# A change to a kernel

A Trainium2 kernel in raw Bass. Each change is traced through the code before it is run; then its result is given, and at the end why.

## The inputs

The reference program's inputs, by name, type and shape:

~~~text
L0_attn_x: float32 [4, 1024, 256]
L0_attn_W_xproj: float32 [130, 256]
L0_attn_dt_bias: float32 [2]
L0_attn_A_log: float32 [2]
L0_attn_D: float32 [2]
L0_ffn_w1: float32 [256, 1024]
L0_ffn_b1: float32 [1024]
L0_ffn_w2: float32 [1024, 256]
L0_ffn_b2: float32 [256]
L1_attn_Wqkv: float32 [256, 768]
L1_attn_bqkv: float32 [768]
L1_attn_Wout: float32 [256, 256]
L1_attn_bout: float32 [256]
L1_attn_omega: float32 [2, 16, 16, 32]
L1_attn_quad_nodes: float32 [2]
L1_attn_quad_weights: float32 [2]
L1_ffn_router_w: float32 [8, 256]
L1_ffn_expert_bias: float32 [8]
L1_ffn_w1: float32 [8, 512, 256]
L1_ffn_w3: float32 [8, 512, 256]
L1_ffn_w2: float32 [8, 256, 512]
L1_ffn_sw1: float32 [2, 512, 256]
L1_ffn_sw3: float32 [2, 512, 256]
L1_ffn_sw2: float32 [2, 256, 512]
~~~

## The kernel

This version passes the check below. Parts that the changes do not touch are left out, as marked.

~~~python
from contextlib import ExitStack
import numpy as np
import concourse.bass as bass
from concourse import mybir
F32 = mybir.dt.float32
I32 = mybir.dt.int32
ALU = mybir.AluOpType
ACT = mybir.ActivationFunctionType
AX = mybir.AxisListType
P = 128
BATCH, SEQ, D = 4, 1024, 256
KD = D // P
CHUNK = 128
STEPS = SEQ // CHUNK
TOK = BATCH * CHUNK
# ... lines 16 to 19 left out
PAIRS = HEADS1 // 2
VP = 32
EXPERTS, SHARED, TOPK, HID = 8, 2, 2, 512
HM = HID // P
F32R = mybir.dt.float32r
WCOLS = 2 * KD * HID + HM * D
W1AT, W3AT, W2AT = 0, KD * HID, 2 * KD * HID
TILES = STEPS * BATCH
SLOT = 256
EC = 1024
GROUPS = (TILES * P * TOPK - EXPERTS) // SLOT + EXPERTS
SLOTS = GROUPS * SLOT
PARTS = ((0, 0), (0, 1), (1, 0))
ZERO_DMAS = 13
XW = D + 4
# ... lines 35 to 37 left out
def prime(eng, sems):
    for sem in sems:
        eng.sem_inc(sem, PRIMED)
class Chain:
    def __init__(self, eng, sem, per_turn):
        self.eng, self.sem, self.per_turn, self.base, self.n = eng, sem, per_turn, 0, 0
# ... lines 44 to 47 left out
    def mark(self, ins):
        ins.then_inc(self.sem, 1)
        self.n += 1
    def wait(self):
        self.eng.wait_ge(self.sem, self.base + self.n)
# ... lines 53 to 56 left out
    ve = chain.eng
# ... lines 58 to 68 left out
def wait(eng, sem, value):
    if not isinstance(value, int) or value > 0:
        eng.wait_ge(sem, value)
# ... lines 72 to 86 left out
KB = 1024
# ... lines 88 to 93 left out
XHL_AT = XR_AT + 2 * BATCH * XW * 4
AFTER_XHL = XHL_AT + 2 * 2 * KD * TOK * 4
ZZ_AT = RAW_AT - 2 * BATCH * D * 4
XTS_AT = 28 * KB + 64
# ... lines 98 to 106 left out
    def at(name, shape, offset, dt=F32):
# ... lines 108 to 114 left out
class Ahead:
    def __init__(self, nc, ctx, base):
        def at(name, shape, offset, dt=F32):
            return nc.alloc_sbuf_tensor_at("s_" + name, shape, dt, offset=base + offset)
        def sem(name):
            return ctx.enter_context(nc.semaphore("s_" + name))
# ... lines 121 to 123 left out
        self.xts = at("xts", [P, 2, KD, TOK], XTS_AT, F32R)
# ... lines 125 to 129 left out
        self.sq = at("sq", [P, BATCH, 2 * D], SQ_AT)
        self.whl = at("whl", [P, 2, SHARED, WCOLS], WHL_AT, F32R)
        self.tri = at("tri", [P, P], TRI_AT)
        self.xr = at("xr", [P, 2, BATCH, XW], XR_AT)
# ... lines 134 to 141 stand in the diff
    wq = e[:, 0:at].rearrange("p (t k n) -> p t k n", t=2, k=KD)
    wo = e[:, at:at + 2 * KD * D].rearrange("p (t k n) -> p t k n", t=2, k=KD)
    om = e[:, at + 2 * KD * D:].rearrange("p (t k n) -> p t k n", t=2, k=PAIRS)
    return wq, wo, om
def phase_mixer(nc, x, xt, w, per_head, masks, w1, b1, w2, b2, later, ident, x2, xg, zeros_done, arow, drow,
                ps, ids, rows_out, x2_stored, later_rows, early, x0, x0_in, fc, nodes, weights, wqkv, wout, bqkv, omega, ahead):
    NB = BATCH * HEADS0
# ... lines 149 to 152 left out
    with ExitStack() as ctx:
        at, sb = placed(nc, ahead.base, "b_", [[AFTER_BQ, ZZ_AT], [RAW_AT, XHL_AT], [AFTER_XHL, nc.sbuf_usable_end - ahead.base]])
        held = []
        def sem(name):
            held.append(nc.alloc_semaphore(name="b_" + name))
            return held[-1]
        w1s = sb("w1", [P, 2, KD, MT * P], F32R)
        w2s = sb("w2", [P, 2, MT, D], F32R)
        xhl = sb("xhl", [P, 2, 2, KD, TOK], F32R)
# ... lines 162 to 189 left out
        xts = at("xts", [P, 2, KD, TOK], XTS_AT)
# ... lines 191 to 197 left out
        sums = at("sums", [P, NB * P], XHL_AT + 4 * KB)
        after = at("after", [P, NB * P], SQ_AT)
# ... lines 200 to 209 left out
        Y, ST, BC, BR, H, O = 0, 2, 3, 0, 4, 6
        G, T = (1, 3), (2, 0)
# ... lines 212 to 220 left out
        s = {n: sem(n) for n in names if n != "stored"}
        s["stored"] = x2_stored
        xt_in = [sem(f"xt_in{k}") for k in range(2)]
        first_in = [sem(f"first_in{n}") for n in range(STEPS)]
        xr_in = [sem(f"xr_in{k}") for k in range(2)]
# ... lines 226 to 263 left out
        def _(sp):
# ... lines 265 to 273 left out
            def store_sums(part):
                lo, hi = NB * parts[part].start, NB * parts[part].stop
                sp.wait_ge(s["rows_out"], 2 * part + 1)
                sp.dma_start(arow.rearrange("c (n l) -> (c n) l", l=P)[lo:hi], turned_rows[0:hi - lo, part, 0]).then_inc(s["rows_stored"], 16)
                sp.wait_ge(s["rows_stored"], 32 * part + 16)
            def store_growth(part):
                lo, hi = NB * parts[part].start, NB * parts[part].stop
                sp.wait_ge(s["rows_out"], 2 * part + 2)
                sp.dma_start(drow.rearrange("c f (n l) -> (c f n) l", l=P)[lo:hi], turned_rows[0:hi - lo, part, 1]).then_inc(s["rows_stored"], 16)
# ... lines 283 to 301 left out
            def body(i, k):
                more = has_ssd(i) and (not isinstance(i, int) or i + 2 < STEPS)
                if more:
                    sp.wait_ge(s["bc_done"], i + 1)
                    sp.wait_ge(s["proj"], 2)
                    sp.dma_start(xts[:, k], xt[i + 2]).then_inc(xt_in[k], 16)
# ... lines 308 to 337 left out
        def _(gp):
# ... lines 339 to 355 left out
            def body(i, k):
# ... lines 357 to 360 left out
                for m in range(MT):
                    if has_ffn(i):
# ... lines 363 to 365 left out
                        gp.tensor_tensor(hhl[:, m % 4, 1], h[:, m % 4], hhl[:, m % 4, 0].bitcast(F32), ALU.subtract).then_inc(s["hlo_ready"], 1)
# ... lines 367 to 370 left out
                    if m == 4 and has_ssd(i):
                        gp.wait_ge(s["x1_ready"], i + 1)
                        wait(gp, "z_ready", i - 1)
# ... lines 374 to 377 left out
        def _(pe):
# ... lines 379 to 391 left out
            def rows_of(i, k):
# ... lines 393 to 397 left out
                wait(pe, "xlo_ready", 2 * i)
# ... lines 399 to 416 left out
            def turn(i, kd):
# ... lines 418 to 426 left out
                mm.then_inc(s["turned"], 1)
            def up(i, k, m):
                if m == 0:
                    pe.wait_ge(s["xhi_ready"], 2 * (i + 1))
                    pe.wait_ge(s["xlo_ready"], 2 * (i + 1))
                wait(pe, "h_ready", MT * i + m - 1)
                for q in range(3 * KD):
                    kd, (wp, xp) = q // 3, PARTS[q % 3]
                    mm = pe.matmul(ps[:, H + m % 2, :], w1s[:, wp, kd, m * P:(m + 1) * P], xhl[:, k, xp, kd, :],
                                   start=q == 0, stop=q == 3 * KD - 1)
                mm.then_inc(s["h_done"], 1)
            def down(i, m):
# ... lines 439 to 443 left out
                for b in range(BATCH):
                    lo = (b % 2) * D
# ... lines 446 to 659 left out
        def _(ve):
# ... lines 661 to 751 left out
            def new_state(i):
                ve.wait_ge(s["st_done"], i + 1)
                for b in range(HALF):
                    for hd in range(HEADS0):
                        lo = b * D + hd * HEADDIM0
# ... lines 757 to 786 left out
            def low(i, k, kd):
                ve.wait_ge(s["xhi_ready"], 2 * i + kd + 1)
                ve.tensor_tensor(xhl[:, k, 1, kd, :], ps[:, T[kd], :], xhl[:, k, 0, kd, :].bitcast(F32), ALU.subtract).then_inc(s["xlo_ready"], 1)
# ... lines 790 to 903 left out
def phase_attention(nc, x2, bout, masks, x3, routed_w, wlo, ps, ids, rows_out, x2_stored, x3_stored, early, x0, fc, ahead, shared_w):
    with ExitStack() as ctx:
        at, sb = placed(nc, ahead.base, "c_", [[WHL_AT + 8 * KB, WHL_AT + 24 * KB], [WHL_AT + 32 * KB, WHL_AT + 48 * KB],
                                               [AFTER_XHL, nc.sbuf_usable_end - ahead.base], [AFTER_BQ, ZZ_AT + BATCH * D * 4]])
        def sem(name):
            return ctx.enter_context(nc.semaphore("c_" + name))
# ... lines 910 to 913 left out
        xts, qkt, nrm, nrmi, bq, qk, sq = ahead.xts, ahead.qkt, ahead.nrm, ahead.nrmi, ahead.bq, ahead.qk, ahead.sq
# ... lines 915 to 937 left out
        ehi_ready = sem("ehi_ready")
        elo_ready = sem("elo_ready")
# ... lines 940 to 944 left out
        s = {n: sem(n) for n in names if n != "stored"}
# ... lines 946 to 948 left out
        FB, SC, KT, OB, X = 0, 2, 4, 5, 6
        SU = 2 * P
        LAST = STEPS - 1
        PAIRS_ALL = PAIRS * STEPS
# ... lines 953 to 967 left out
        def last_rows(i):
            return isinstance(i, int) and i == STEPS
# ... lines 970 to 1046 left out
        def _(gp):
            def split_expert_weights(i, chunks):
                for c in chunks:
# ... lines 1050 to 1054 left out
                    gp.tensor_tensor(elo[:], eraw[:, k], ehi[:].bitcast(F32), ALU.subtract).then_inc(elo_ready, 1)
# ... lines 1056 to 1115 left out
        def _(pe):
# ... lines 1117 to 1121 left out
            def x_step(i, name, a, n):
                step = step_of(i, name, a)
                xp = x_bank(i, name, a)
# ... lines 1125 to 1159 left out
                else:
                    for h in range(2):
                        b = 2 * a + h
                        mm = split3(ps[:, xp, h * D:(h + 1) * D], lambda p, kd: ctxt[:, p, kd, b * P:(b + 1) * P],
# ... lines 1164 to 1168 left out
            def features(i, t):
# ... lines 1170 to 1175 left out
                for c, (lp, rp) in enumerate(PARTS):
# ... lines 1177 to 1181 left out
            def scores(n, u):
                pe.wait_ge(s["exp_done"], 2 * (n + 1))
                wait(pe, "mask_done", n)
                for b in range(BATCH):
                    for h in range(2):
                        cols, f = slice(b * P, (b + 1) * P), slice(FD * h, FD * (h + 1))
                        mm = pe.matmul(ps[:, SC + h, cols], kf[f, u % 4, cols], qf[f, u % 4, cols], start=True, stop=True)
# ... lines 1189 to 1194 left out
            def context(i, n, u):
                if u == 0:
                    pe.wait_ge(s["x_free"], x_index(i, "FV", 1) + 1)
                pe.wait_ge(s["mask_done"], n + 1)
# ... lines 1199 to 1218 left out
            def turn_shared_rows():
                pe.wait_ge(ahead.x_in[0], 16)
                pe.wait_ge(s["clip_done"], PAIRS_ALL)
# ... lines 1222 to 1224 left out
                mm.then_inc(ahead.turned, 1)
            def body(i):
                for t in range(PAIRS):
# ... lines 1228 to 1232 left out
                        turn_keys(*pair(i, t, 1))
                    x_steps(i, t, B_)
                    if pair(i, t, 2) is not None:
                        context(i, *pair(i, t, 2))
# ... lines 1237 to 1243 stand in the diff
                for _, _, name, a, n, h in x_at(i, t, point):
                    if name in HI:
                        act.wait_ge(s["x_done"], n + 1)
                        dst = {"FT": xts, "FN": qkt, "BC": ctxt}[name][:, 0, a, :]
                        act.activation(dst, ps[:, x_bank(i, name, a), :], ACT.Copy).then_inc(s["x_hi"], 1)
            def exponentials(n, u):
                act.wait_ge(s["clip_done"], n + 1)
                wait(act, "pair_done", n - 3)
                for q, (dst, bias) in enumerate(((qf, QBIAS), (kf, KBIAS))):
# ... lines 1253 to 1266 left out
            def shared_high(n):
# ... lines 1268 to 1270 left out
                act.activation(ahead.whl[:, 0, 0, cols], ahead.raw[:, cols], ACT.Copy).then_inc(ahead.raw_hi, 1)
# ... lines 1272 to 1284 left out
            def body(i):
                for t in range(PAIRS):
# ... lines 1287 to 1294 left out
                    if t == 2 and is_step(i - 2) and not last_rows(i):
                        normalise(i - 1)
                    x_high(i, t, C_)
                    if t == 3 and last_rows(i):
# ... lines 1299 to 1312 left out
        def _(ve):
# ... lines 1314 to 1353 left out
            def shared_low(n):
                ve.wait_ge(ahead.raw_hi, n + 1)
                ve.wait_ge(elo_out, 16 * EN)
                cols = slice(n * CC, (n + 1) * CC)
                ve.tensor_tensor(ahead.whl[:, 1, 0, cols], ahead.raw[:, cols], ahead.whl[:, 0, 0, cols].bitcast(F32), ALU.subtract).then_inc(ahead.raw_lo, 1)
            def split_shared_rows():
                ve.wait_ge(ahead.turned, 1)
                ve.wait_ge(s["qn_ready"], 2 * (STEPS - 1))
                ve.tensor_copy(ahead.xhl[:, 0, 0], ps[:, FB:FB + KD, :]).then_inc(ahead.xhi_ready, 1)
                ve.wait_ge(ahead.xhi_ready, 1)
                ve.tensor_tensor(ahead.xhl[:, 0, 1], ps[:, FB:FB + KD, :], ahead.xhl[:, 0, 0].bitcast(F32), ALU.subtract).then_inc(ahead.xlo_ready, 1)
# ... lines 1365 to 1368 left out
            def mask(n, u):
                ve.wait_ge(s["score_done"], n + 1)
                wait(ve, "pair_done", n - 1)
                ve.tensor_tensor(sm[:, u % 2].rearrange("p h b t -> p (h b) t"), ps[:, SC:SC + 2, :].rearrange("p h (b t) -> p (h b) t", t=P),
                                 tri[:].unsqueeze(1).to_broadcast([P, 2 * BATCH, P]), ALU.mult).then_inc(s["mask_done"], 1)
# ... lines 1374 to 1403 left out
            def row_moments(ch):
                ch.wait()
                ch.mark(ve.tensor_tensor(mean, stats[:, :, 1], stats[:, :, 4], ALU.add))
                ch.mark(ve.tensor_tensor(half_, stats[:, :, 1], stats[:, :, 4], ALU.subtract))
# ... lines 1408 to 1432 left out
            def body(i):
# ... lines 1434 to 1438 left out
                for t in range(PAIRS):
# ... lines 1440 to 1462 left out
                    if is_step(i - 2) and t == (2 if last_rows(i) else 1):
                        row_chain(rows, i)
                    if back and t == 7 and not last_rows(i):
                        rows.turn(i - 1)
# ... lines 1467 to 1473 stand in the diff
            with ve.Fori(2, LAST) as i:
                body(i)
            body(LAST)
            body(STEPS)
def phase_shared(nc, x3, x3_stored, xs_stored, ps, ids, rows_out, sw, rw, rb, masks, xs, routed_w, wall, wall_in, pos, pay, tile_expert, tile_expert_f, zeros_done, xg, ahead, shared_hl):
    E = EXPERTS
    with ExitStack() as ctx:
        def sb(name, shape, dt=F32):
            return ctx.enter_context(nc.sbuf_tensor("d_" + name, shape, dt))
        def sem(name):
            return ctx.enter_context(nc.semaphore("d_" + name))
        whl, tri, xr, xhl = ahead.whl, ahead.tri, ahead.xr, ahead.xhl
        fence = sb("fence", [P, (AFTER_XHL - WHL_AT) // 4])
        ones = nc.alloc_sbuf_tensor_at("d_ones", [P, P], F32, offset=ahead.base + ONES_AT)
        xts = sb("xts", [P, KD, TOK])
        act_h = sb("act_h", [P, 2, TOK])
        g = sb("g", [P, 2, TOK])
# ... lines 1491 to 1502 stand in the diff
        block = ctx.enter_context(nc.Block())
        NM = SHARED * HM
        PAIR = STEPS // 2
        LAST = STEPS - 1
        ROWS = 16 * BATCH * TOPK
        T, H, O = 0, 2, 6
        BIG = 3.0e38
        assert W3AT == CC and W2AT == 2 * CC
        whlf = whl[:].rearrange("p t e n -> p t (e n)")
        spare = lambda e, lo, n: wall[:, e, lo:lo + n]
# ... lines 1513 to 1518 left out
        def small(*shape):
# ... lines 1520 to 1522 left out
            lo = used[0]
            used[0] += n
            assert used[0] <= WCOLS
            flat_ = wall[:, 3, lo:lo + n]
# ... lines 1527 to 1547 left out
        def turned(n):
            return xts[:] if n < 2 else kept[:, n - 2]
        @block.sync
        def _(sp):
            def load_rows(n):
                sp.dma_start(rows[:, n - 2], x3[n]).then_inc(rows_in[n - 2], 16)
            def load_expert(e):
                sp.dma_start(wall[:, e], routed_w[:, e]).then_inc(wall_in, 16)
            for dst, src in ((rws, rw), (rbs, rb.partition_broadcast(P)), (ones[:], masks[2])):
                sp.dma_start(dst, src).then_inc(s["consts_in"], 16)
            for n in range(2, STEPS - 2):
# ... lines 1559 to 1570 stand in the diff
            load_expert(7)
            for i in range(LAST):
                k = i % 2
                sp.wait_ge(s["z_ready"], i + 1)
# ... lines 1575 to 1577 left out
                if i == 1:
                    sp.wait_ge(s["xhi_ready"], i + 3)
                    sp.wait_ge(s["routed"], 1)
                    load_expert(3)
                if i == 2:
                    for e in range(SHARED):
                        sp.dma_start(shared_hl[:, e], whl[:, :, e].bitcast(F32)).then_inc(s["kept_out"], 16)
                if i == 3:
                    sp.wait_ge(s["xlo_ready"], i + 3)
                    load_expert(4)
                if i == 4:
                    sp.wait_ge(s["staged"], 2 * ROWS)
                    load_expert(6)
                if i == 5:
                    sp.wait_ge(s["xlo_ready"], LAST)
                    load_expert(5)
# ... lines 1594 to 1597 left out
        def _(gp):
# ... lines 1599 to 1604 left out
            def scatter(i, src, done):
                gp.tensor_copy(src[:, :, D:XW], pay[:, i * BATCH:(i + 1) * BATCH, :]).then_inc(s["paid"], 1)
                gp.wait_ge(s["paid"], n_paid)
# ... lines 1608 to 1611 left out
            for i in (2, 3, 0, 4, 1, 5, 6, 7):
                n_paid += 1
                if i < 2:
                    gp.wait_ge(s["stage_in"], 32)
                    scatter(i, stage[:, i], s["staged"])
# ... lines 1617 to 1619 left out
            gp.wait_ge(s["staged"], 2 * ROWS)
# ... lines 1621 to 1623 left out
        def _(pe):
            def transposes(src):
                for kd in range(KD):
                    for b in range(BATCH):
                        mm = pe.transpose(ps[:, T + kd, b * P:(b + 1) * P], src[:, b, kd * P:(kd + 1) * P], ids[:])
                mm.then_inc(s["turned"], 1)
            def turn_for_logits(n):
                if n < 2:
                    pe.wait_ge(x_in[n], 16)
                else:
                    pe.wait_ge(rows_in[n - 2], 16)
                if n > 0:
                    pe.wait_ge(s["lg_ready"], n)
                transposes(rows_of(n))
            def logits(n):
                pe.wait_ge(s["xt_ready"], n + 1)
                if n == 0:
                    pe.wait_ge(s["consts_in"], 16 * 3)
                xt = turned(n)
                for b in range(BATCH):
                    for kd in range(KD):
                        mm = pe.matmul(ps[:, T + 1, b * E:(b + 1) * E], xt[:, kd, b * P:(b + 1) * P], rws[:, kd, :],
                                       start=kd == 0, stop=kd == KD - 1)
                mm.then_inc(s["logits_done"], 1)
            def sums():
                pe.wait_ge(s["sel_ready"], 1)
                sel = tmp.rearrange("p t e -> p (t e)")
                pe.matmul(ps[:, T, 0:TILES * E], tri[:], sel, start=True, stop=True)
                pe.matmul(ps[:, T + 1, 0:TILES * E], ones[:], sel, start=True, stop=True).then_inc(s["sums_done"], 1)
            def down(i, m, first=False):
                n = NM * i + m
                pe.wait_ge(s["ghi_ready"], n + 1)
                pe.wait_ge(s["glo_ready"], n + 1)
                if m == 0:
                    wait(pe, s["z_ready"], i)
                if first and m % HM == 0:
                    pe.wait_ge(s["raw_lo"], 3 * (m // HM) + 3)
                for b in range(BATCH):
                    for q, (gp_, wp_) in enumerate(PARTS):
                        lo = W2AT + (m % HM) * D
                        mm = pe.matmul(ps[:, O + b // 2, (b % 2) * D:(b % 2 + 1) * D], ghl[:, m % 4, gp_, b * P:(b + 1) * P],
# ... lines 1665 to 1670 stand in the diff
                pe.wait_ge(s["xhi_ready"], i + 1)
                pe.wait_ge(s["xlo_ready"], i + 1)
                for m in range(NM):
                    n = NM * i + m
                    e, tile = m // HM, m % HM
# ... lines 1676 to 1699 stand in the diff
        @block.scalar
        def _(act):
            def high(n):
                act.wait_ge(raw_in[n], 16)
# ... lines 1704 to 1711 stand in the diff
            def body(j, k):
                i = 2 * j + k
                zeroth, first = is_turn(j, k, 0), is_turn(j, k, 1)
                for m in range(NM):
                    n = NM * i + m
# ... lines 1717 to 1729 stand in the diff
            def last_normalise():
                act.wait_ge(s["last_ready"], 1)
                act.wait_ge(x3_stored, PRIMED + 16 * (STEPS - 1))
                for b in range(BATCH):
# ... lines 1734 to 1741 stand in the diff
            V = ve
            ch = Chain(ve, s["own"], 0)
            by_e = lambda ap: ap.unsqueeze(1).to_broadcast([P, TILES, E])
            by_t = lambda ap: ap.unsqueeze(2).to_broadcast([P, TILES, E])
            def low(n):
                ve.wait_ge(s["raw_hi"], n + 1)
                cols = slice(n * CC, (n + 1) * CC)
                V.tensor_tensor(whlf[:, 1, cols], raw[:, cols], whlf[:, 0, cols].bitcast(F32), ALU.subtract).then_inc(s["raw_lo"], 1)
            def split_kept(i, k, src):
                wait(ve, s["h_done"], 2 * NM * (i - 1))
# ... lines 1752 to 1762 stand in the diff
                                rbs.unsqueeze(1).to_broadcast([P, BATCH, E]), ALU.add).then_inc(s["lg_ready"], 1)
            def largest(k):
                ch.link(V.tensor_reduce(m_[:, k], lg, AX.X, ALU.max))
                ch.link(V.tensor_tensor(cand, lg, by_t(m_[:, k]), ALU.is_lt))
                ch.link(V.scalar_tensor_tensor(cand, cand, float(E), by_e(iota), ALU.mult, ALU.add))
            def chosen(k):
# ... lines 1769 to 1774 left out
                else:
                    V.tensor_tensor(tmp, oh0, oh1, ALU.add).then_inc(s["sel_ready"], 1)
                    V.tensor_tensor(idx, m_[:, 1], m_[:, 0], ALU.subtract).then_inc(s["diff_ready"], 1)
            def probabilities():
# ... lines 1779 to 1782 left out
                ch.mark(V.tensor_tensor(pay[:, :, 2], prob[:, 0], prob[:, 1], ALU.subtract))
                ch.mark(V.tensor_copy(pay[:, :, 3], prob[:, 1]))
            def running_counts():
                ve.wait_ge(s["sums_done"], 1)
                ch.mark(V.tensor_copy(incl, ps[:, T, 0:TILES * E].rearrange("p (t e) -> p t e", e=E)))
                V.tensor_copy(tot, ps[:, T + 1, 0:TILES * E].rearrange("p (t e) -> p e t", e=E)).then_inc(s["sums_read"], 1)
# ... lines 1789 to 1793 left out
            def expert_counts():
                ch.mark(V.tensor_copy(cnt[:, 0, 0:1], last[:, 0:1]))
                ch.link(V.tensor_tensor(cnt[:, 0, 1:E], last[:, 1:E], last[:, 0:E - 1], ALU.subtract))
# ... lines 1797 to 1800 left out
                ch.link(V.tensor_tensor(cnt[:, 3], cnt[:, 2], cnt[:, 1], ALU.subtract))
                ch.link(V.tensor_tensor(cnt[:, 4], last, cnt[:, 0], ALU.subtract))
                ch.link(V.tensor_tensor(cnt[:, 4], cnt[:, 3], cnt[:, 4], ALU.subtract))
# ... lines 1804 to 1809 left out
            def places():
                ch.link(V.tensor_tensor(cum, cum, tot, ALU.subtract))
# ... lines 1812 to 1818 left out
            def output(i, k, before):
                ve.wait_ge(s["g_used"], NM * (i + 1))
# ... lines 1821 to 1827 left out
                last_.then_inc(s["z_ready"], 1)
            def body(j, k):
                i = 2 * j + k
                zeroth, first = is_turn(j, k, 0), is_turn(j, k, 1)
                for m in range(NM):
                    n = NM * i + m
                    ve.wait_ge(s["silu_done"], n + 1)
                    ve.wait_ge(s["h_done"], 2 * n + 2)
# ... lines 1836 to 1853 stand in the diff
                        if m == 2:
                            largest(1)
                        if m == 3:
                            ve.wait_ge(s["xt_ready"], STEPS)
                            split_kept(2, 0, kept[:, 0])
# ... lines 1859 to 1868 left out
                    elif m == 5 and not zeroth and not is_turn(j, k, LAST - 1):
                        split_kept(i + 1, 1 - k, kept[:, i - 1] if isinstance(i, int) else kept[:, bass.ds(i - 1, 1)].rearrange("p i k n -> p (i k) n"))
            def last_rows():
                mean, half_, v, r, t_, nb = (last_small[:, k, :] for k in range(6))
                for b in range(BATCH):
                    ch.mark(ve.bn_stats(last_stats[:, b, :], last_z[:, b, :]))
                ch.wait()
                ch.mark(ve.tensor_tensor(mean, last_stats[:, :, 1], last_stats[:, :, 4], ALU.add))
                ch.mark(ve.tensor_tensor(half_, last_stats[:, :, 1], last_stats[:, :, 4], ALU.subtract))
                ch.link(ve.tensor_tensor(v, last_stats[:, :, 2], last_stats[:, :, 5], ALU.add))
                ch.mark(ve.tensor_scalar(mean, mean, -0.5, None, ALU.mult))
                ch.mark(ve.tensor_tensor(half_, half_, half_, ALU.mult))
                ch.link(ve.tensor_scalar(v, v, 1.0 / D, EPS, ALU.mult, ALU.add))
# ... lines 1882 to 1889 stand in the diff
            ch.mark(V.tensor_copy(gidx, gidxi))
            in_turns(ve, LAST, body)
            output(LAST - 1, 0, PAIR - 1)
def phase_experts(nc, wall, wall_in, wlo, tile_expert, tile_expert_f, ps, ids, xg, xs, xs_stored, ahead, shared_hl, last_x3, last_xs, last_out, xs_rows, out_rows, rows_out):
    SB = SLOT // P
    with ExitStack() as ctx:
        def sb(name, shape, dt=F32):
            return ctx.enter_context(nc.sbuf_tensor("e_" + name, shape, dt))
        def sem(name):
            return ctx.enter_context(nc.semaphore("e_" + name))
        whl = sb("whl", [P, 2, 2, WCOLS], F32R)
        xr = sb("xr", [P, 2, SB, XW])
        paid = sb("paid", [P, GROUPS, SB, XW - D])
# ... lines 1903 to 1905 left out
        xhl = sb("xhl", [P, 2, 2, KD, SLOT], F32R)
        act_h = sb("act_h", [P, HM, SLOT])
        g = sb("g", [P, HM, SLOT])
        ghl = sb("ghl", [P, HM, 2, SLOT], F32R)
# ... lines 1910 to 1928 left out
        f = {n: sem("f_" + n) for n in names}
        rows_in = [sem(f"rows_in{k}") for k in range(STEPS)]
        shared_up_in = [sem(f"shared_up_in{k}") for k in range(SHARED)]
        shared_down_in = [sem(f"shared_down_in{k}") for k in range(SHARED)]
        names = ("turned", "whi_dve", "whi_act", "whi_gp", "xhi_ready", "xlo_ready", "h_done", "silu_done", "g_ready",
                 "ghi_ready", "glo_ready", "g_used", "y_ready", "slot_ready", "slot_own", "paid_in")
        s = {n: sem(n) for n in names}
        x_in = [sem(f"x_in{k}") for k in range(2)]
        scattered = sem("scattered")
        up_lo_in = [sem(f"up_lo_in{k}") for k in range(2)]
        down_lo_in = [sem(f"down_lo_in{k}") for k in range(2)]
# ... lines 1940 to 1944 left out
        T, H, O = 0, 2, 6
        part = [slice(q * QC, (q + 1) * QC) for q in range(NQ)]
        NM = SHARED * HM
        ALL_H = HM * GROUPS
# ... lines 1949 to 1955 left out
        def _(sp):
            def up_low(e, k):
                sp.dma_start(whl[:, k, 1, 0:W2AT].bitcast(F32), wlo[:, bass.ds(e * WCOLS, W2AT)]).then_inc(up_lo_in[k], 16)
            def down_low(e, k):
                sp.dma_start(whl[:, k, 1, W2AT:WCOLS].bitcast(F32), wlo[:, bass.ds(e * WCOLS + W2AT, WCOLS - W2AT)]).then_inc(down_lo_in[k], 16)
            for k in range(2):
                sp.dma_start(xr[:, k], xgv[k]).then_inc(x_in[k], 16)
            def body(j, k):
                i = 2 * j + k
                if not is_turn(j, k, GROUPS - 1):
                    e = expert_of(sp, i + 1)
                    wait(sp, s["h_done"], HM * i)
                    up_low(e, 1 - k)
                    wait(sp, s["g_used"], HM * i)
                    down_low(e, 1 - k)
                if not isinstance(i, int) or i + 2 < GROUPS:
                    sp.wait_ge(s["turned"], i + 1)
                    sp.dma_start(xr[:, k], xgv[i + 2]).then_inc(x_in[k], 16)
                if is_turn(j, k, 0):
                    sp.dma_start(paid[:], xgv[:, :, :, D:XW].rearrange("n p b d -> p n b d")).then_inc(s["paid_in"], 16)
# ... lines 1976 to 1978 left out
            def shared_weights(n):
                k = SLOT_OF[n]
                sp.wait_ge(s["h_done"], HM * (GROUPS - 1 + n))
                sp.dma_start(whl[:, k, :, 0:W2AT].bitcast(F32), shared_hl[:, n, :, 0:W2AT]).then_inc(shared_up_in[n], 16)
                sp.wait_ge(s["g_used"], HM * (GROUPS - 1 + n))
                sp.dma_start(whl[:, k, :, W2AT:WCOLS].bitcast(F32), shared_hl[:, n, :, W2AT:WCOLS]).then_inc(shared_down_in[n], 16)
# ... lines 1985 to 2005 left out
        def _(gp):
            gp.wait_ge(wall_in, 16 * EXPERTS)
            def high(e, k):
                gp.tensor_copy(whl[:, k, 0, part[2]], wall[:, e, part[2]]).then_inc(s["whi_gp"], 1)
# ... lines 2010 to 2015 left out
            def body(j, k):
                i = 2 * j + k
                if not is_turn(j, k, GROUPS - 1):
                    e = expert_of(gp, i + 1)
                    wait(gp, s["g_used"], HM * i)
# ... lines 2021 to 2023 left out
            first = expert_of(gp, 0)
            high(first, 0)
            gp.wait_ge(s["whi_gp"], 1)
            gp.tensor_tensor(whl[:, 0, 1, part[2]], wall[:, first, part[2]], whl[:, 0, 0, part[2]].bitcast(F32), ALU.subtract).then_inc(down_lo_in[0], 16)
# ... lines 2028 to 2039 left out
        def _(act):
            act.wait_ge(wall_in, 16 * EXPERTS)
            def high(e, k):
                act.activation(whl[:, k, 0, part[1]], wall[:, e, part[1]], ACT.Copy).then_inc(s["whi_act"], 1)
            def output(i, k):
                act.wait_ge(s["g_used"], HM * (i + 1))
# ... lines 2046 to 2051 left out
            def body(j, k):
                i = 2 * j + k
                last = is_turn(j, k, GROUPS - 1)
                for m in range(HM):
                    n = HM * i + m
                    act.wait_ge(s["h_done"], n + 1)
                    wait(act, s["g_ready"], n - 3)
                    act.activation(act_h[:, m], ps[:, H + m, 0:SLOT], ACT.Silu).then_inc(s["silu_done"], 1)
# ... lines 2060 to 2062 left out
                    if m == 1 and not last:
                        wait(act, s["h_done"], HM * i)
                        high(expert_of(act, i + 1), 1 - k)
                    act.wait_ge(s["g_ready"], n + 1)
                    wait(act, s["g_used"], n - 3)
                    act.activation(ghl[:, m, 0], g[:, m], ACT.Copy).then_inc(s["ghi_ready"], 1)
# ... lines 2069 to 2075 left out
            for m in range(NM):
                act.wait_ge(f["h7_done"], 2 * m + 1)
                if m < 2:
                    act.wait_ge(s["g_ready"], ALL_H - 2 + 2 * m)
                else:
                    act.wait_ge(f["g7_ready"], m - 1)
                act.activation(act7[:, m % 2], ps[:, H + 2 * (m % 2), :], ACT.Silu).then_inc(f["silu7_done"], 1)
# ... lines 2083 to 2093 left out
        def _(pe):
            def turn(k, i, rows_in):
                pe.wait_ge(x_in[k], 16 * rows_in)
                wait(pe, s["xlo_ready"], i - 1)
# ... lines 2098 to 2100 left out
                mm.then_inc(s["turned"], 1)
# ... lines 2102 to 2107 left out
            def up7(m):
                e, tile = m // HM, m % HM
                if m < 2:
                    pe.wait_ge(s["g_ready"], ALL_H - 2 + 2 * m)
# ... lines 2112 to 2115 left out
                for w, at in enumerate((W1AT, W3AT)):
                    for q in range(3 * KD):
                        kd, (xp, wp) = q // 3, PARTS[q % 3]
                        lo = at + kd * HID + tile * P
# ... lines 2120 to 2122 left out
            def down7(m):
# ... lines 2124 to 2130 left out
                for b in range(BATCH):
                    for q, (gp_, wp_) in enumerate(PARTS):
                        lo = W2AT + (m % HM) * D
# ... lines 2134 to 2137 left out
            def down(i, k, m, turn_of=None):
                n = HM * i + m
                pe.wait_ge(s["ghi_ready"], n + 1)
                pe.wait_ge(s["glo_ready"], n + 1)
# ... lines 2142 to 2145 left out
                for b in range(SB):
                    for q, (gp_, wp_) in enumerate(PARTS):
                        lo = W2AT + m * D
                        mm = pe.matmul(ps[:, O + k, b * D:(b + 1) * D], ghl[:, m, gp_, b * P:(b + 1) * P], whl[:, k, wp_, lo:lo + D],
                                       start=m == 0 and q == 0 and b == 0, stop=m == HM - 1 and q == 2, skip_group_check=True)
                mm.then_inc(s["g_used"], 1)
            def body(j, k):
                i = 2 * j + k
                for m in range(HM):
                    n = HM * i + m
                    if m == 0:
                        pe.wait_ge(s["xhi_ready"], i + 1)
                        pe.wait_ge(s["xlo_ready"], i + 1)
# ... lines 2159 to 2161 left out
                    wait(pe, s["g_ready"], n - 3)
                    for w, at in enumerate((W1AT, W3AT)):
                        for q in range(3 * KD):
                            kd, (xp, wp) = q // 3, PARTS[q % 3]
                            lo = at + kd * HID + m * P
                            mm = pe.matmul(ps[:, H + m, w * SLOT:(w + 1) * SLOT], whl[:, k, wp, lo:lo + P], xhl[:, k, xp, kd, :],
                                           start=q == 0, stop=q == 3 * KD - 1)
                    mm.then_inc(s["h_done"], 1)
# ... lines 2170 to 2191 left out
        def _(ve):
            def high(e, k):
                ve.tensor_copy(whl[:, k, 0, part[0]], wall[:, e, part[0]]).then_inc(s["whi_dve"], 1)
# ... lines 2195 to 2199 left out
                ve.tensor_copy(xhl[:, k, 0], turned_rows(i, k)).then_inc(s["xhi_ready"], 1)
            def x_low(i, k):
                ve.wait_ge(s["xhi_ready"], i + 1)
                ve.tensor_tensor(xhl[:, k, 1], turned_rows(i, k), xhl[:, k, 0].bitcast(F32), ALU.subtract).then_inc(s["xlo_ready"], 1)
# ... lines 2204 to 2224 left out
            first = expert_of(ve, 0)
# ... lines 2226 to 2241 left out
                    ve.tensor_tensor(g[:, m], ps[:, H + m, SLOT:2 * SLOT], act_h[:, m], ALU.mult).then_inc(s["g_ready"], 1)
# ... lines 2243 to 2256 left out
                    ve.tensor_tensor(ghl[:, m, 1], g[:, m], ghl[:, m, 0].bitcast(F32), ALU.subtract).then_inc(s["glo_ready"], 1)
# ... lines 2258 to 2334 left out
        ps = ctx.enter_context(nc.psum_tensor("ps", [P, 8, 512], F32))
        ahead = Ahead(nc, ctx, nc.sbuf_base)
# ... lines 2337 to 2348 left out
            wall = sb("wall", [P, EXPERTS, WCOLS], ctx=inner)
# ... lines 2350 to 2378 left out
        for lo in (D, D + P):
# ... lines 2380 to 2406 left out
~~~

## The check

Each version is built for the chip and then run in the instruction-level simulator with its race detector on. The run must end, and the outputs must be finite and agree with the reference within bounds. A version can fail by a data race, a semaphore race, a deadlock, NaN or inf, wrong values, a read of memory that it has not written, or a refusal by the build. The simulator fills memory that was never written with NaN and refuses most reads of bytes that still belong to an earlier tile.

## Change 1, to the kernel above

~~~diff
--- before.py
+++ after.py
@@ -134,8 +134,8 @@
         self.xhl = at("xhl", [P, 2, 2, KD, TOK], XHL_AT, F32R)
         self.raw_in = [sem(f"raw_in{n}") for n in range(NCH)]
         self.x_in = [sem(f"x_in{k}") for k in range(2)]
-        self.raw_hi, self.raw_lo, self.turned, self.xhi_ready, self.xlo_ready = (
-            sem(n) for n in ("raw_hi", "raw_lo", "turned", "xhi_ready", "xlo_ready"))
+        self.raw_hi, self.raw_lo, self.turned, self.xhi_ready, self.xlo_ready, self.h_done = (
+            sem(n) for n in ("raw_hi", "raw_lo", "turned", "xhi_ready", "xlo_ready", "h_done"))
 def next_weights(early):
     e = early[:]
     at = 2 * KD * 3 * D
@@ -1237,7 +1237,20 @@
                     x_steps(i, t, C_)
                     if last_rows(i) and t == 3:
                         turn_shared_rows()
+            def first_shared_tile():
+                pe.wait_ge(ahead.xhi_ready, 1)
+                pe.wait_ge(ahead.xlo_ready, 1)
+                pe.wait_ge(ahead.raw_lo, 2)
+                pe.wait_ge(s["mask_done"], PAIRS_ALL)
+                for w, lo in enumerate((W1AT, W3AT)):
+                    for q in range(3 * KD):
+                        kd, (xp, wp) = q // 3, PARTS[q % 3]
+                        at_ = lo + kd * HID
+                        mm = pe.matmul(ps[:, SC + w, :], ahead.whl[:, wp, 0, at_:at_ + P], ahead.xhl[:, 0, xp, kd, :],
+                                       start=q == 0, stop=q == 3 * KD - 1)
+                    mm.then_inc(ahead.h_done, 1)
             everything(pe, body)
+            first_shared_tile()
         @block.scalar
         def _(act):
             def x_high(i, t, point):
@@ -1467,7 +1480,7 @@
                         row_stats(rows, i)
                     if isinstance(i, int) and i == LAST and 4 <= t < 6:
                         shared_low(t - 4)
-                    if last_rows(i) and t == 4:
+                    if last_rows(i) and t == 3:
                         split_shared_rows()
             body(0)
             body(1)
@@ -1491,12 +1504,12 @@
         ghl = sb("ghl", [P, 4, 2, TOK], F32R)
         z = rows_out
         names = ("consts_in", "iota_set", "xt_ready", "logits_done", "lg_ready",
-                 "h_done", "silu_done", "g_ready", "ghi_ready", "glo_ready", "g_used", "z_ready", "paid", "stage_in", "staged",
+                 "silu_done", "g_ready", "ghi_ready", "glo_ready", "g_used", "z_ready", "paid", "stage_in", "staged",
                  "last_ready", "last_out", "kept_out", "diff_ready", "ex_ready", "sel_ready", "sums_done", "sums_read", "routed", "own")
         s = {n: sem(n) for n in names}
         s["stored"] = xs_stored
-        s["raw_hi"], s["raw_lo"], s["turned"], s["xhi_ready"], s["xlo_ready"] = (
-            ahead.raw_hi, ahead.raw_lo, ahead.turned, ahead.xhi_ready, ahead.xlo_ready)
+        s["raw_hi"], s["raw_lo"], s["turned"], s["xhi_ready"], s["xlo_ready"], s["h_done"] = (
+            ahead.raw_hi, ahead.raw_lo, ahead.turned, ahead.xhi_ready, ahead.xlo_ready, ahead.h_done)
         x_in, raw_in = ahead.x_in, ahead.raw_in
         rows_in = [sem(f"rows_in{n}") for n in range(2, STEPS)]
         scattered = [sem(f"scattered{k}") for k in range(2)]
@@ -1559,12 +1572,12 @@
                 load_rows(n)
             sp.wait_ge(x3_stored, PRIMED + 16 * (STEPS - 1))
             load_rows(STEPS - 2)
+            for e in range(3):
+                load_expert(e)
             sp.wait_ge(s["last_out"], 1)
             sp.dma_start(x3[STEPS - 1], z[:]).then_inc(x3_stored, 16)
             sp.wait_ge(x3_stored, PRIMED + 16 * STEPS)
             load_rows(STEPS - 1)
-            for e in range(3):
-                load_expert(e)
             sp.wait_ge(s["raw_lo"], NCH)
             for n in range(2):
                 sp.dma_start(stage[:, n, :, 0:D], x3[n]).then_inc(s["stage_in"], 16)
@@ -1665,6 +1678,14 @@
                                        whl[:, wp_, m // HM, lo:lo + D],
                                        start=m == 0 and q == 0 and b % 2 == 0, stop=m == NM - 1 and q == 2, skip_group_check=True)
                 mm.then_inc(s["g_used"], 1)
+            def up(k, e, m):
+                for w, at in enumerate((W1AT, W3AT)):
+                    for q in range(3 * KD):
+                        kd, (xp, wp) = q // 3, PARTS[q % 3]
+                        lo = at + kd * HID + (m % HM) * P
+                        mm = pe.matmul(ps[:, H + 2 * (m % 2) + w, :], whl[:, wp, e, lo:lo + P], xhl[:, k, xp, kd, :],
+                                       start=q == 0, stop=q == 3 * KD - 1)
+                    mm.then_inc(s["h_done"], 1)
             def body(j, k):
                 i = 2 * j + k
                 zeroth, first = is_turn(j, k, 0), is_turn(j, k, 1)
@@ -1676,24 +1697,20 @@
                     if zeroth and tile == 0:
                         pe.wait_ge(s["raw_lo"], 3 * e + 2)
                     wait(pe, s["g_ready"], n - 1)
-                    for w, at in enumerate((W1AT, W3AT)):
-                        for q in range(3 * KD):
-                            kd, (xp, wp) = q // 3, PARTS[q % 3]
-                            lo = at + kd * HID + tile * P
-                            mm = pe.matmul(ps[:, H + 2 * (m % 2) + w, :], whl[:, wp, e, lo:lo + P], xhl[:, k, xp, kd, :],
-                                           start=q == 0, stop=q == 3 * KD - 1)
-                        mm.then_inc(s["h_done"], 1)
-                    if zeroth:
-                        logits(m)
-                        if m + 1 < STEPS:
-                            turn_for_logits(m + 1)
-                    elif first:
-                        if m == 4:
-                            sums()
+                    if not (zeroth and m == 0):
+                        up(k, e, m)
+                    if zeroth and m > 0:
+                        logits(m - 1)
+                    if first and m == 0:
+                        logits(STEPS - 1)
+                    if first and m == 4:
+                        sums()
                     if m >= 2:
                         down(i, m - 2, zeroth)
                     elif not zeroth:
                         down(i - 1, NM + m - 2)
+                    if zeroth and m > 0:
+                        turn_for_logits(m)
             in_turns(pe, LAST, body)
             for m in range(NM - 2, NM):
                 down(LAST - 1, m)
@@ -1704,8 +1721,8 @@
                 act.activation(whlf[:, 0, n * CC:(n + 1) * CC], raw[:, n * CC:(n + 1) * CC], ACT.Copy).then_inc(s["raw_hi"], 1)
             def copy_turned(n):
                 act.wait_ge(s["turned"], n + 1)
-                if n < 2:
-                    act.wait_ge(s["xlo_ready"], n + 1)
+                if n == 0:
+                    act.wait_ge(s["xlo_ready"], 1)
                 if n > 0:
                     act.wait_ge(s["logits_done"], n)
                 act.activation(turned(n).rearrange("p k n -> p (k n)"), ps[:, T:T + KD, :].rearrange("p k n -> p (k n)"), ACT.Copy).then_inc(s["xt_ready"], 1)
@@ -1717,13 +1734,17 @@
                     act.wait_ge(s["h_done"], 2 * n + 1)
                     wait(act, s["g_ready"], n - 1)
                     act.activation(act_h[:, m % 2], ps[:, H + 2 * (m % 2), :], ACT.Silu).then_inc(s["silu_done"], 1)
+                    if zeroth and m == 0:
+                        high(2)
                     act.wait_ge(s["g_ready"], n + 1)
                     wait(act, s["g_used"], n - 3)
                     act.activation(ghl[:, m % 4, 0], g[:, m % 2], ACT.Copy).then_inc(s["ghi_ready"], 1)
-                    if zeroth and m < 3:
-                        high(3 + m)
-                    if zeroth and m + 1 < STEPS:
-                        copy_turned(m + 1)
+                    if zeroth and m > 0:
+                        copy_turned(m)
+                    if zeroth and 1 <= m <= 3:
+                        high(2 + m)
+                    if zeroth and m == 3:
+                        last_normalise()
                     if first and m == 3:
                         act.wait_ge(s["diff_ready"], 1)
                         act.activation(ex, idx, ACT.Exp).then_inc(s["ex_ready"], 1)
@@ -1734,8 +1755,6 @@
                     last = act.activation(z[:, b, :], last_z[:, b, :], ACT.Identity, bias=last_small[:, 5, b:b + 1], scale=last_small[:, 3, b:b + 1])
                 last.then_inc(s["last_out"], 1)
             copy_turned(0)
-            high(2)
-            last_normalise()
             in_turns(act, LAST, body)
         @block.vector
         def _(ve):
@@ -1752,11 +1771,6 @@
                 ve.tensor_copy(xhl[:, k, 0], src).then_inc(s["xhi_ready"], 1)
                 ve.wait_ge(s["xhi_ready"], i + 1)
                 ve.tensor_tensor(xhl[:, k, 1], src, xhl[:, k, 0].bitcast(F32), ALU.subtract).then_inc(s["xlo_ready"], 1)
-            def split_x(i, k):
-                ve.wait_ge(s["turned"], i + 1)
-                ve.tensor_copy(xhl[:, k, 0], ps[:, T:T + KD, :]).then_inc(s["xhi_ready"], 1)
-                ve.wait_ge(s["xhi_ready"], i + 1)
-                ve.tensor_tensor(xhl[:, k, 1], ps[:, T:T + KD, :], xhl[:, k, 0].bitcast(F32), ALU.subtract).then_inc(s["xlo_ready"], 1)
             def take_logits(n):
                 ve.wait_ge(s["logits_done"], n + 1)
                 V.tensor_tensor(lg[:, n * BATCH:(n + 1) * BATCH, :], ps[:, T + 1, 0:BATCH * E].rearrange("p (t e) -> p t e", e=E),
@@ -1836,18 +1850,25 @@
                     wait(ve, s["ghi_ready"], n - 1)
                     wait(ve, s["glo_ready"], n - 1)
                     ve.tensor_tensor(g[:, m % 2], ps[:, H + 2 * (m % 2) + 1, :], act_h[:, m % 2], ALU.mult).then_inc(s["g_ready"], 1)
+                    if zeroth and m > 0:
+                        take_logits(m - 1)
+                    if first and m == 0:
+                        take_logits(STEPS - 1)
                     ve.wait_ge(s["ghi_ready"], n + 1)
                     ve.tensor_tensor(ghl[:, m % 4, 1], g[:, m % 2], ghl[:, m % 4, 0].bitcast(F32), ALU.subtract).then_inc(s["glo_ready"], 1)
                     if zeroth:
-                        take_logits(m)
-                        if m == 0:
-                            split_x(1, 1)
-                        if m < 3:
-                            low(3 + m)
+                        if m < 4:
+                            low(2 + m)
+                        if m == 2:
+                            last_rows()
+                        if m == 5:
+                            ve.wait_ge(s["xt_ready"], 2)
+                            split_kept(1, 1, xts[:])
                     if m == 1 and not zeroth:
                         output(i - 1, 1 - k, j + k - 1)
                     if first:
                         if m == 0:
+                            ve.wait_ge(s["lg_ready"], STEPS)
                             largest(0)
                         if m == 1:
                             chosen(0)
@@ -1882,8 +1903,6 @@
                 ch.link(ve.scalar_tensor_tensor(v, half_, 0.25, v, ALU.mult, ALU.add))
                 rsqrt(ch, v, r, t_, last_smalli)
                 ve.tensor_tensor(nb, mean, r, ALU.mult).then_inc(s["last_ready"], 1)
-            last_rows()
-            low(2)
             ve.wait_ge(s["iota_set"], 3)
             ve.wait_ge(s["consts_in"], 16 * 3)
             ch.mark(V.tensor_copy(iota, ioti))
~~~

### Trace

1. The hunks in order.
   - `Ahead`: adds semaphore `h_done`.
   - Attention PE: new `first_shared_tile()` after `everything(pe, body)`; it writes PSUM banks SC+0 and SC+1 (2, 3), reads `ahead.whl` and `ahead.xhl`, and increments `ahead.h_done` twice.
   - Attention VectorE: `split_shared_rows()` moves from t=4 to t=3 of `body(STEPS)`.
   - Shared names: `h_done` is now ahead's.
   - Shared sync: `load_expert(0..2)` moves ahead of the `last_out` wait.
   - Shared PE: `up` is factored out and skipped for (zeroth, m=0); logits lag one m; `turn_for_logits(m)` comes after `down`.
   - Shared ScalarE: `high(2)` and `last_normalise` move into the zeroth body, where `copy_turned(m)` and `high(2+m)` now come one m later.
   - Shared VectorE: `split_x` becomes `split_kept(1, 1, xts[:])` at m=5; `take_logits` lags; `low(2..5)` runs at m=0..3; `last_rows` runs at m=2.

2. Are the banks of the early tile the ones its readers use? In shared H=2, so m=0 reads `H + 2*(m % 2)` = 2 and VectorE reads 3. In attention SC=2, giving 2 and 3. They agree. W1 goes first, as in `up`, so `h_done` 1 means W1 and 2 means W3; ScalarE waits `2*n + 1` = 1 and VectorE 2. `up(k, e, 1)` then gives 3 and 4. The totals are unchanged.

3. Are the early operands written and intact? `WCOLS` = 2·2·512 + 4·256 = 3072 words, 12 KiB. W1 and W3 of expert 0 are columns 0..2047, so high is WHL_AT+0..8 KiB and low WHL_AT+24..32 KiB. Attention's free-list spans there are 8..24 and 32..48 KiB, so no tile taken from them touches either. Chunks 0 and 1 (CC = W3AT = 1024) are exactly these columns; `shared_low(0)` and `(1)` run at t=4, 5 of `body(LAST)` and bring `raw_lo` to 2. Each low waits for its high, so `raw_lo >= 2` covers both halves. The moving tile is covered by `xhi_ready >= 1` and `xlo_ready >= 1`.

4. Can banks 2, 3 still be in use? Their printed reader is `mask`, which reads `ps[:, SC:SC + 2, :]`; `pe.wait_ge(s["mask_done"], PAIRS_ALL)` covers the last one. The body of `x_bank`, which could name SC for a last projection, is left out. The printed constants give X=6, with FB, KT and OB elsewhere.

5. Does `split_shared_rows` at t=3 block VectorE on PE? It waits `ahead.turned >= 1`, which PE issues in `turn_shared_rows` at t=3 after `x_steps(i, t, C_)`. That waits `clip_done` of all pairs; the tail handles earlier-stage pairs, with context two turns after its pair started. A cycle would need a PE step at or before that point to depend on VectorE work placed after the split. The x tables and most of the VectorE body are left out. No printed line makes such a dependence; the point stays open. The other wait, `qn_ready >= 14`, concerns steps already past.

6. Shared, m=0. PE passes `raw_lo >= 2` and issues nothing. ScalarE did `copy_turned(0)` (turned 1, xlo_ready 1, hence after the PSUM reads of the split), then Silu of bank 2, then `high(2)` before its `g_ready` wait. VectorE makes g, waits `ghi_ready`, then runs `low(2)` on `raw_hi` 3. No cycle.

7. m=1. PE: `up` into banks 4, 5; `logits(0)` needs `xt_ready` 1 (met) and overwrites bank 1 after ScalarE copied it; `turn_for_logits(1)` needs `lg_ready` 1, from `take_logits(0)` at VectorE m=1, itself after `logits_done` 1. ScalarE `copy_turned(1)` needs turned 2 and `logits_done` 1, so `xts` is not overwritten under `logits(0)`. The dropped `xlo_ready` wait for n=1 protected `split_x` reads of PSUM, which no longer exist.

8. m=2..4. PE m=2: `logits(1)` needs `xt_ready` 2; `down(0)` needs `raw_lo` 3, given by VectorE at m=0. VectorE m=2: `take_logits(1)`, then `low(4)` needs `raw_hi` 5 from `high(4)` after `copy_turned(2)`; that copy needs PE's turn 2, which needs `lg_ready` 2, already issued. Then `last_rows` gives `last_ready`. ScalarE m=3: `high(5)`, then `last_normalise`; VectorE m=3 needs only Silu and ghi issued earlier. PE m=4 needs `raw_lo` 5, and `down(4)` at m=6 needs 6; VectorE m=3 ends with 6. All close.

9. m=5 and the handoff. `xts[:]` holds tile 1 once `xt_ready` is 2; tiles from 2 on go to `kept`, so it stays. `split_kept(1,1,...)` waits `h_done >= 0`, raises xhi and xlo to 2, and writes `xhl[:, 1]`; shape [P, KD, TOK] matches `kept[:, 0]`. PE turn 1 waits 2 and 2. At m=7 PE waits for `rows_in` of tile 7, which needs `last_out` from ScalarE m=3: met. In turn 1, m=0, `logits(7)` needs `xt_ready` 8 from ScalarE m=7; `take_logits(7)` gives `lg_ready` 8; `largest(0)` waits for it. `sums` at m=4 still follows `sel_ready`, after all logits are read from bank 1.

10. Does the delayed `last_normalise` leave z overwritten too early? The x3 store reads z; `output(0)` comes at turn 1, m=1. VectorE has passed `logits_done` 8, reached through `rows_in` of tile 7, loaded only after `x3_stored` reached PRIMED + 16·STEPS. Ordered.

11. Does `load_expert(0..2)` overwrite something `last_rows` still reads? The placement of `last_z`, `last_stats` and `last_small` is left out. Attention's free list stops at `ZZ_AT + BATCH * D * 4`, and ZZ_AT = RAW_AT − 8 KiB, which points to `last_z` in the 4 KiB below raw. Raw is 24 KiB; stage loads and `load_expert(7)` wait `raw_lo >= NCH`, which suggests raw in experts 6 and 7 and `last_z` at the end of expert 5. `small` carves expert 3, loaded only after `routed`. Both would be outside experts 0..2.

12. Then does `kept` hit `last_z` before it is read? Six tiles of 4 KiB would fill experts 4 and 5, agreeing with loads 4 and 5 being gated on `xlo_ready`. The end of expert 5 would be tile 7, written by `copy_turned(7)` at ScalarE m=7, after `last_normalise` on that engine and after the store and reload. Tiles 2 and 3, written earlier, would lie in expert 4. This is consistent but rests on inferred addresses.

13. Chain use: `last_rows` is called in the statically unrolled zeroth turn, so its `own` counts follow issue order; `ch` is created before, and both moved functions are defined before `in_turns` runs. The removed `split_x` has no remaining caller.

14. Forecast. No printed line fails. The riskiest new access is the PE write to banks 2 and 3 in attention, closed against its printed reader by `mask_done >= PAIRS_ALL`. The residual risks are unseen bank choices, the placement of `last_*`, and the earlier VectorE wait on `turned`. A pass is the likelier result.

Verdict before the run: it passes the check (chance of passing: 73 in 100).

### Result

The version passed the check. It also gave the right result on a Trainium2 chip.

## Why change 1 passed

A near version failed with a data race:

~~~text
RaceCondition: Single-core race (core 0)
READ(wall) without proper synchronization with prior op WRITE(wall) which is DVE instruction #1229, but this READ is only synchronized with DVE instructions through #1228.
Prior Instruction I-9704 : DVE TensorTensor wait:S[d_logits_done]>=8 out=[dt.float32@wall_set+9440:[[24576, 128], [1, 32]]] in=[dt.float32@ps_set+512:[[4096, 128], [1, 32]], dt.float32@wall_set+12080:[[24576, 128], [0, 4], [1, 8]]] op=AluOpType.add  update:S[d_lg_ready]++1
[cut]
~~~

From that version to this one:

~~~diff
--- before.py
+++ after.py
@@ -1869,4 +1869,5 @@
                     if first:
                         if m == 0:
+                            ve.wait_ge(s["lg_ready"], STEPS)
                             largest(0)
                         if m == 1:
~~~

The weak place is the first `largest(0)` of turn 1, which reads `lg`. The change moves the last `take_logits(STEPS - 1)` to `first` and m=0, after the write of `g` and before `ve.wait_ge(s["ghi_ready"], n + 1)`.

In the old order `take_logits(7)` ended the zeroth turn, ahead of the `g` write at n=8. ScalarE waits `g_ready` 9 before it raises `ghi_ready` to 9, so VectorE's wait on that value also covered everything VectorE issued up to that `g`, the logits included. Now the logits follow `g`, and the same wait stops one instruction short.

The message fits: the prior write is DVE #1229, with `S[d_logits_done]>=8` and `S[d_lg_ready]++1`, while the read is "only synchronized with DVE instructions through #1228", likely that `g`. The message is cut before the reader; it is likely `largest(0)`'s `tensor_reduce`.

The added `ve.wait_ge(s["lg_ready"], STEPS)` waits for the eighth increment, that of the named write. The rule is the Trainium skill's VectorE page: program order alone does not make a same-engine read-after-write safe. The page also reports that one intervening VectorE op removed staleness in its test; the `ghl` subtract intervenes, so harm on the chip from the near version is not shown here.

The trace in hindsight. The forecast was right. Step 9 holds the deciding fact: `take_logits(7)` gives `lg_ready` 8 and "`largest(0)` waits for it". It did not say that moving the logits past `g` made this wait necessary, and step 14 ranked the PE write to banks 2 and 3 as riskiest instead. No step's conclusion proved false. One clause of step 8 is too narrow: VectorE at m=3 does not need "only Silu and ghi", since `take_logits(2)` also waits `logits_done` 3 and `low(5)` waits `raw_hi` 6, which `high(5)` gives on ScalarE ahead of `last_normalise`; no cycle follows.

Steps 4, 5, 11 and 12 rested on left-out lines or inferred addresses. The pass settles for the simulator that the earlier split closes no cycle, and that no bank or `last_z` conflict was found. The message's `wall_set+9440` lies between 9216 and 12288, so `lg` is in expert 3, which step 11 says `small` carves.

To carry over. When a write moves later on one VectorE queue, recheck each later same-engine read that was ordered only through another engine's reply to an earlier instruction; if the write now follows that instruction, the read needs a wait that covers the write, such as one on the write's own semaphore, or an explicit drain.
